# A change to a kernel

A Trainium2 kernel in Tile for eight cores. Each change is traced through the code before it is run; then its result is given, and at the end why.

## The inputs

From the reference program:

~~~python
kernel_name = 'mk_adj_preln_d4_adj_r2_604ab9'
~~~

The reference program's inputs, by name, type and shape, before any split over the cores:

~~~text
x: bfloat16 [4096, 128]
adj: bfloat16 [4096, 4096]
L0_gnn_W: bfloat16 [128, 128]
L0_gnn_b: bfloat16 [128]
L0_gnn_gamma: bfloat16 [128]
L0_gnn_beta: bfloat16 [128]
L1_gnn_W: bfloat16 [128, 128]
L1_gnn_b: bfloat16 [128]
L2_gnn_W: bfloat16 [128, 128]
L2_gnn_B: bfloat16 [128]
L2_gnn_mu: bfloat16 [1]
L2_gnn_sigma: bfloat16 [1]
L3_gnn_weight: bfloat16 [128, 128]
L3_gnn_bias: bfloat16 [128]
~~~

## The kernel

This version passes the check below.

~~~python
import math
from contextlib import ExitStack
import concourse.bass as bass
from concourse import mybir
BF = mybir.dt.bfloat16
F32 = mybir.dt.float32
ACT = mybir.ActivationFunctionType
ALU = mybir.AluOpType
AX = mybir.AxisListType
def input_shard_spec():
    a = ("core_a", "core_b", "hbm")
    return {"x": (a, None), "adj": (a, None)}
def kernel(tc, ins, outs):
    nc = tc.nc
    adj, out = ins["adj"], outs[0]
    G = [list(range(8))]
    with ExitStack() as es:
        pool = es.enter_context(tc.sbuf_pool(name="sb", bufs=1))
        st = es.enter_context(tc.sbuf_pool(name="st", bufs=3))
        ps = es.enter_context(tc.psum_pool(name="ps", bufs=2))
        def T(shape, dt, name, tag=None):
            return pool.tile(shape, dt, name=name, tag=tag or name)
        xn = T([128, 4, 128], BF, "xn")
        nc.sync.dma_start(out=xn[:], in_=ins["x"][:, :].rearrange("(p t) f -> p t f", t=4))
        W = [T([128, 128], BF, n) for n in ["L0_gnn_W", "L1_gnn_W", "L2_gnn_W", "L3_gnn_weight"]]
        nc.scalar.dma_start(out=W[0][:], in_=ins["L0_gnn_W"][:, :])
        b0 = T([128, 128], BF, "b0")
        nc.scalar.dma_start(out=b0[:], in_=bass.AP(ins["L0_gnn_b"], 0, [[0, 128], [1, 128]]))
        nc.scalar.preload_act_table_set("natural_log_exp_and_others")
        raw = [[T([128, 1024], BF, f"raw{t}{c}") for c in range(4)] for t in range(4)]
        adjv = adj[:, :].rearrange("(p t) c -> t p c", t=4)
        for t in range(4):
            for c in range(4):
                nc.sync.dma_start(out=raw[t][c][:], in_=adjv[t][:, c * 1024:(c + 1) * 1024])
        B2 = T([128, 128], BF, "B2")
        musg = T([128, 2], BF, "musg")
        cols = T([128, 3], BF, "cols")
        b3 = T([1, 128], BF, "b3")
        nc.sync.dma_start(out=musg[:, 0:1], in_=bass.AP(ins["L2_gnn_mu"], 0, [[0, 128], [1, 1]]))
        nc.sync.dma_start(out=musg[:, 1:2], in_=bass.AP(ins["L2_gnn_sigma"], 0, [[0, 128], [1, 1]]))
        for k, n in enumerate(["L0_gnn_gamma", "L0_gnn_beta", "L1_gnn_b"]):
            nc.sync.dma_start(out=cols[:, k:k + 1], in_=bass.AP(ins[n], 0, [[1, 128], [1, 1]]))
        for k, n in enumerate(["L1_gnn_W", "L2_gnn_W", "L3_gnn_weight"]):
            nc.sync.dma_start(out=W[k + 1][:], in_=ins[n][:, :])
        nc.sync.dma_start(out=B2[:], in_=bass.AP(ins["L2_gnn_B"], 0, [[0, 128], [1, 128]]))
        nc.sync.dma_start(out=b3[:], in_=bass.AP(ins["L3_gnn_bias"], 0, [[128, 1], [1, 128]]))
        pid = nc.vector.partition_id()
        wz = T([128, 512], BF, "wz")
        nc.vector.memset(wz[:], 0.0)
        ident = T([128, 128], BF, "ident")
        nc.gpsimd.memset(ident[:], 1.0)
        nc.gpsimd.affine_select(out=ident[:], in_=ident[:], pattern=[[-1, 128]], compare_op=ALU.is_equal,
                                fill=0.0, base=0, channel_multiplier=1)
        odiv = T([128, 1], BF, "odiv")
        nc.gpsimd.memset(odiv[:], 1.0 / 128)
        mhalf = T([128, 4], F32, "mhalf")
        nc.gpsimd.memset(mhalf[:], -0.5)
        tiny = T([128, 1], F32, "tiny")
        nc.gpsimd.memset(tiny[:], 1e-12)
        ones = T([128, 128], BF, "ones")
        nc.gpsimd.memset(ones[:], 1.0)
        onesf = T([128, 128], F32, "onesf")
        nc.gpsimd.memset(onesf[:], 1.0)
        cen = T([128, 128], BF, "cen")
        nc.vector.tensor_scalar(cen[:], ident[:], -1.0 / 128, None, ALU.add)
        nid = T([128, 128], BF, "nid")
        nc.vector.tensor_scalar(nid[:], ident[:], -1.0, 1.0, ALU.mult, ALU.add)
        at = [T([128, 32, 128], BF, f"at{b}") for b in range(4)]
        S = [T([128, 32, 128], BF, f"S{b}") for b in range(4)]
        bnst = T([128, 4, 6], F32, "bnst")
        bnall = T([128, 8, 24], F32, "bnall")
        ev0 = [e[:, h] for e in [T([128, 2, 8, 128], BF, f"ev0{h}", tag=f"evo{h}") for h in range(2)] for h in range(2)]
        def bcst(cc, s, dst, src):
            inc = cc.remote_dma_broadcast_einops(dst, src, remote_sem=s, repeat="R p f -> S p R f")
            cc.wait_inc(s, inc, acquire=[dst])
        def blk(b):
            return slice(b * 128, (b + 1) * 128)
        class Plan:
            now, act, aq, late = 0.0, 0.0, [], []
        P = Plan()
        P.aq, P.late = [], []
        def later(t, fn):
            P.late.append((t, len(P.late), fn))
        def flush(t):
            while True:
                due = [e for e in P.late if e[0] <= t]
                if due:
                    e = min(due)
                    P.late[P.late.index(e)] = (1e9, e[1], None)
                    e[2]()
                    continue
                if P.aq and max(P.act, P.aq[0][0]()) <= t:
                    ready, cost, fn = P.aq.pop(0)
                    P.act = max(P.act, ready()) + cost
                    fn(P.act)
                    continue
                break
        def until(ok):
            t = P.now
            while not ok():
                t += 0.1
                flush(t)
        def step(dt):
            P.now += dt
            flush(P.now)
        xT = T([128, 512], BF, "xT")
        res = [xT]
        def ln_blk(b, Wl, emit, tag="m", onact=False):
            lnp = ps.tile([128, 512], F32, name="lnp", tag=tag)
            xs = st.tile([128, 128], BF, name="xs")
            sq = st.tile([128, 128], BF, name="sq")
            hh = st.tile([128, 128], BF, name="hh")
            rst = st.tile([128, 1], F32, name="rst")
            rr = list(res)
            def p0():
                for k, r in enumerate(rr):
                    nc.tensor.matmul(lnp[:, 0:128], lhsT=cen[:], rhs=r[:, blk(b)], start=k == 0, stop=k == len(rr) - 1)
            def p1():
                if onact:
                    nc.scalar.activation(sq[:], lnp[:, 0:128], ACT.Square)
                    nc.scalar.activation(hh[:], lnp[:, 0:128], ACT.Relu)
                    return
                nc.vector.tensor_copy(xs[:], lnp[:, 0:128])
                nc.vector.tensor_tensor(sq[:], xs[:], xs[:], ALU.mult)
                nc.vector.tensor_scalar(hh[:], xs[:], 0.0, None, ALU.max)
            def p2():
                nc.tensor.matmul(lnp[:, 256:257], lhsT=sq[:], rhs=odiv[:], start=True, stop=True)
                nc.tensor.matmul(lnp[:, 128:256], lhsT=hh[:], rhs=Wl[:], start=True, stop=True)
            def p3():
                nc.vector.tensor_scalar(rst[:], lnp[:, 256:257], 1e-5, None, ALU.add)
                nc.gpsimd.tensor_tensor(rst[:], rst[:], mhalf[:, 0:1], ALU.pow)
            def p4():
                emit(lnp[:, 128:256], rst)
            return p0, p1, p2, p3, p4
        es.enter_context(tc.manual_schedule(engines={mybir.EngineType.PE, mybir.EngineType.DVE,
                                                     mybir.EngineType.Activation, mybir.EngineType.Pool}))
        colf = T([128, 3], F32, "colf")
        hb1 = T([128, 1], F32, "hb1")
        msf = T([128, 2], F32, "msf")
        gc = T([128, 4], F32, "gc")
        gd = T([128, 3], F32, "gd")
        def consts():
            nc.vector.tensor_copy(colf[:], cols[:])
            nc.vector.tensor_scalar(hb1[:], colf[:, 2:3], 0.5, None, ALU.mult)
            nc.vector.tensor_copy(msf[:], musg[:])
            nc.vector.reciprocal(gc[:, 0:1], msf[:, 0:1])
            nc.vector.tensor_scalar(gc[:, 1:2], gc[:, 0:1], 2.0, None, ALU.mult)
            nc.vector.tensor_tensor(gc[:, 2:3], msf[:, 1:2], msf[:, 1:2], ALU.mult)
            nc.vector.reciprocal(gc[:, 2:3], gc[:, 2:3])
            nc.vector.tensor_scalar(gc[:, 2:3], gc[:, 2:3], -0.5, None, ALU.mult)
            nc.vector.tensor_tensor(gc[:, 3:4], gc[:, 0:1], gc[:, 0:1], ALU.mult)
            nc.vector.tensor_tensor(gc[:, 3:4], gc[:, 3:4], gc[:, 2:3], ALU.mult)
            nc.vector.reciprocal(gd[:, 0:1], msf[:, 1:2])
            nc.vector.tensor_scalar(gd[:, 0:1], gd[:, 0:1], 0.5 ** 0.5, None, ALU.mult)
            nc.vector.tensor_scalar(gd[:, 2:3], gc[:, 3:4], math.log(2 / math.pi ** 0.5), None, ALU.add)
            nc.vector.scalar_tensor_tensor(gd[:, 1:2], gd[:, 0:1], -1.0, gc[:, 0:1], ALU.mult, ALU.mult)
        u = [T([128, 4096], F32, f"u{b}") for b in range(4)]
        flat = [[m[b][:].rearrange("p a b -> p (a b)") for b in range(4)] for m in (at, S)]
        def mask(b, h=2):
            sl = slice(0, 4096) if h == 2 else slice(h * 2048, h * 2048 + 2048)
            nc.vector.tensor_scalar(flat[1][b][:, sl], flat[0][b][:, sl], 0.5, None, ALU.is_lt)
            if h == 0:
                return
            d = flat[1][b][:, bass.ds(pid * 512 + b * 128, 128)]
            nc.vector.tensor_tensor(d, d, nid[:], ALU.mult)
        def lnop(b, h):
            sl = slice(h * 2048, (h + 1) * 2048)
            nc.scalar.activation(u[b][:, sl], flat[0][b][:, sl], ACT.Ln, bias=tiny[:])
        CH = 1024
        nmul = [0] * 16
        def chunk(m, k, n=1):
            b, c = divmod(k, 4)
            return m[b][:, c * CH:(c + n) * CH]
        def ebuf(k, n=1):
            b, c = divmod(k, 4)
            v = u[b][:].bitcast(BF).rearrange("p (c h x) -> p c h x", c=4, h=2)
            return v[:, c:c + n, 0, :]
        def uop(k, n=2):
            x = chunk(u, k, n)
            nc.scalar.activation(x, x, ACT.Exp, scale=-1.0)
        def qop(k):
            x = chunk(u, k)
            nc.vector.scalar_tensor_tensor(x, x, gc[:, 1:2], x, ALU.subtract, ALU.mult)
        def eop(k, n=2, gauss=False):
            x = chunk(u, k, n).rearrange("p (c x) -> p c x", c=n)
            if gauss:
                nc.scalar.activation(ebuf(k, n), x, ACT.Derivative_Erf, scale=gd[:, 0:1], bias=gd[:, 1:2])
            else:
                nc.scalar.activation(ebuf(k, n), x, ACT.Exp, scale=gc[:, 2:3], bias=gd[:, 2:3])
        def mul(k):
            s_ = chunk(flat[1], k)
            nc.vector.tensor_tensor(s_, s_, ebuf(k)[:, 0, :], ALU.mult)
            nmul[k] = 2
        def pmul(k, h):
            s_ = chunk(flat[1], k)[:, h * 512:(h + 1) * 512]
            nc.gpsimd.tensor_tensor(s_, s_, ebuf(k)[:, 0, h * 512:(h + 1) * 512], ALU.mult)
            nmul[k] += 1
        dn = T([128, 4], F32, "dn")
        d3 = T([128, 4], F32, "d3")
        d3m = T([128, 4], F32, "d3m")
        s0n = T([128, 4, 128], F32, "s0n")
        mine0 = [T([128, 128], BF, f"mine0{b}") for b in range(4)]
        dbc = T([128, 512], F32, "dbc")
        y0 = T([128, 512], F32, "y0")
        with tc.collective(replica_groups=G, shared_outs=ev0 + [bnall[:]], sems=5) as cc:
            def warm(n):
                wp = ps.tile([128, 512], F32, name="wp", tag="acc3", bufs=1)
                for _ in range(n):
                    nc.tensor.matmul(wp[:], lhsT=wz[:, 0:128], rhs=wz[:], start=True, stop=True)
            warm(6)
            xps = ps.tile([128, 512], BF, name="xps", tag="m")
            for t in range(4):
                nc.tensor.transpose(xps[:, blk(t)], xn[:, t, :], ident[:])
            nc.vector.tensor_copy(xT[:], xps[:])
            warm(2)
            lx = ps.tile([128, 512], F32, name="lnp", tag="m")
            nc.tensor.matmul(lx[:], lhsT=cen[:], rhs=xT[:], start=True, stop=True)
            sq0 = T([128, 512], BF, "sq0", tag="r1")
            hh0 = T([128, 512], BF, "hh0", tag="r2")
            rst0 = T([128, 4], F32, "rst0")
            nc.scalar.activation(sq0[:], lx[:], ACT.Square)
            nc.scalar.activation(hh0[:], lx[:], ACT.Relu)
            def tchunk(b, c):
                n = b * 4 + c
                tp = ps.tile([128, 8, 128], BF, name="tp", tag="m" if n >= 5 and n % 3 == 2 else "tp")
                for k in range(8):
                    rr, q = k // 4, k % 4
                    nc.tensor.transpose(tp[:, k, :], raw[b][c][:, rr * 512 + q:(rr + 1) * 512:4], ident[:])
                nc.vector.tensor_copy(at[b][:, c * 8:(c + 1) * 8, :], tp[:])
            def rchunk(b, c):
                for k in range(c * 8, c * 8 + 8):
                    nc.tensor.matmul(rsps[:, b:b + 1], lhsT=at[b][:, k, :], rhs=ones[:, 0:1], start=k == 0, stop=k == 31)
            def rsum(b):
                nc.vector.tensor_scalar(dn[:, b:b + 1], rsps[:, b:b + 1], 1e-6, None, ALU.add)
                nc.gpsimd.tensor_tensor(dn[:, b:b + 1], dn[:, b:b + 1], mhalf[:, 0:1], ALU.pow)
            def rsend(b):
                nc.vector.tensor_scalar(mine0[b][:], s0n[:, b, :], dn[:, b:b + 1], None, ALU.mult)
                bcst(cc, cc.sems[b], ev0[b], mine0[b][:])
            def rdiag(b):
                nc.gpsimd.tensor_scalar(dg[:, blk(b)], ident[:], dn[:, b:b + 1], None, ALU.mult)
            def rdbc(b):
                nc.tensor.matmul(dps[:, blk(b)], lhsT=onesf[:], rhs=dg[:, blk(b)], start=True, stop=True)
            def rd3():
                nc.vector.tensor_scalar(d3[:], rsps[:, 0:4], 1.0, 1e-30, ALU.add, ALU.max)
                nc.vector.tensor_scalar(d3m[:], rsps[:, 0:4], 1.0, 0.0, ALU.add, ALU.is_gt)
            acc = {}
            def unit0(q, b):
                if q == 0:
                    acc[b] = ps.tile([128, 128], F32, name=f"acc{b}", bufs=1)
                for r in range(8):
                    nc.tensor.matmul(acc[b][:], lhsT=ev0[q][:, r, :], rhs=at[b][:, r * 4 + q, :],
                                     start=q == 0 and r == 0, stop=q == 3 and r == 7)
            def lnh(b, h):
                P.act = max(P.act, 7.5 + 3.3 * b + 1.6 * h) + 1.9
                lnop(b, h)
            tchunk(0, 0)
            warm(1)
            pv0 = ps.tile([128, 512], F32, name="lnp", tag="m")
            for b in range(4):
                nc.tensor.matmul(pv0[:, b:b + 1], lhsT=sq0[:, blk(b)], rhs=odiv[:], start=True, stop=True)
            nc.vector.tensor_scalar(rst0[:], pv0[:, 0:4], 1e-5, None, ALU.add)
            nc.gpsimd.tensor_tensor(rst0[:], rst0[:], mhalf[:], ALU.pow)
            pw0 = ps.tile([128, 512], F32, name="lnp", tag="m")
            for b in range(4):
                nc.tensor.matmul(pw0[:, blk(b)], lhsT=hh0[:, blk(b)], rhs=W[0][:], start=True, stop=True)
            rsps = ps.tile([128, 512], F32, name="lnp", tag="m")
            dps = ps.tile([128, 512], F32, name="dps", tag="acc3", bufs=1)
            dg = T([128, 512], F32, "dg", tag="rn")
            units = {10: [(0, 0)], 11: [(0, 1)], 13: [(0, 2)], 14: [(1, 0)], 15: [(1, 1)]}
            for k in range(1, 18):
                b, c = divmod(k, 4)
                if k < 16:
                    tchunk(b, c)
                    if c % 2 == 1:
                        lnh(b, c // 2)
                if k == 3:
                    for j in range(4):
                        nc.vector.scalar_tensor_tensor(s0n[:, j, :], pw0[:, blk(j)], rst0[:, j:j + 1], b0[:], ALU.mult, ALU.add)
                b2, c2 = divmod(k - 2, 4)
                if k >= 2:
                    rchunk(b2, c2)
                    if c2 == 3:
                        rsum(b2)
                    if c2 == 0 and b2 > 0:
                        rsend(b2 - 1)
                    if c2 == 1 and b2 > 0:
                        rdiag(b2 - 1)
                    if c2 == 3 and b2 > 0:
                        rdbc(b2 - 1)
                    if k == 17:
                        nc.vector.tensor_copy(dbc[:, 0:384], dps[:, 0:384])
                for e in units.get(k, []):
                    unit0(*e)
                if k in (9, 13):
                    mask((k - 9) // 4)
            unit0(1, 2)
            rsend(3)
            rdiag(3)
            nc.scalar.preload_act_table_set("exp_and_others")
            for e in [(0, 3), (1, 3), (2, 0)]:
                unit0(*e)
            dps = ps.tile([128, 512], F32, name="lnp", tag="m")
            rdbc(3)
            nc.vector.tensor_copy(dbc[:, 384:512], dps[:, 384:512])
            rd3()
            consts()
            mask(2)
            for e in [(2, 1), (2, 2), (2, 3)]:
                unit0(*e)
            for b in range(4):
                unit0(3, b)
            for b in range(4):
                nc.vector.tensor_tensor(y0[:, blk(b)], acc[b][:], dbc[:, blk(b)], ALU.mult)
                if b > 0:
                    nc.vector.bn_stats(bnst[:, b - 1, :], y0[:, blk(b - 1)])
            nc.vector.bn_stats(bnst[:, 3, :], y0[:, blk(3)])
            bcst(cc, cc.sems[4], bnall[:], bnst[:].rearrange("p a b -> p (a b)"))
            nc.gpsimd.tensor_tensor(d3[:], d3[:], mhalf[:], ALU.pow)
            for k in range(0, 8, 2):
                uop(k)
            warm(12)
        ACTS = [(-1.0, "u", 8, 2), (-0.9, "u", 10, 2), (1.1, "u", 12, 2), (3.5, "u", 14, 1), (5.4, "e", 0, 2), (6.5, "u", 15, 1),
                (8.6, "e", 2, 2), (8.7, "e", 4, 2), (8.8, "e", 6, 1), (13.9, "e", 7, 1), (14.9, "e", 8, 1),
                (17.0, "g", 9, 1), (17.1, "g", 10, 2), (17.2, "g", 12, 2), (17.3, "g", 14, 2)]
        for t, o, k, n in ACTS:
            later(t, {"u": lambda k=k, n=n: uop(k, n), "e": lambda k=k, n=n: eop(k, n),
                      "g": lambda k=k, n=n: eop(k, n, True)}[o])
        for k, t in enumerate([-0.1, 0.0, 1.2, 2.4, 3.6, 6.2, 8.2, 9.8, 11.0]):
            later(t, lambda k=k: qop(k))
        for k in range(4):
            for h in range(2):
                later([7.7, 9.9, 11.2, 13.4][k] + 1.1 * h, lambda k=k, h=h: pmul(k, h))
        for k, t in zip(range(4, 16), [17.9, 18.5, 19.1, 19.6, 20.4, 20.9, 22.0, 22.6, 24.0, 24.6, 26.0, 26.6]):
            later(t, lambda k=k: mul(k))
        later(21.3, lambda: mask(3))
        later(1.0, lambda: nc.vector.tensor_tensor(d3[:], d3[:], d3m[:], ALU.mult))
        ev = [[T([128, 8, 128], BF, f"ev{l}{q}", tag=f"raw{l}{q}") for q in range(4)] for l in range(4)]
        ev4 = [T([128, 8, 2, 128], BF, f"ev4{h}", tag=f"evo{h}") for h in range(2)]
        mine = [[T([128, 128], BF, f"mine{l}{b}") for b in range(4)] for l in range(5)]
        with tc.collective(replica_groups=G, shared_outs=[e[:] for l in ev for e in l] + [e[:] for e in ev4], sems=20) as cc:
            sent = set()
            def send(l, b):
                sent.add((l, b))
                bcst(cc, cc.sems[l * 4 + b], ev[l][b][:], mine[l][b][:])
            ORDER = [(0, 0), (0, 1), (1, 0), (1, 1), (2, 0), (2, 1), (0, 2), (1, 2),
                     (3, 0), (3, 1), (2, 2), (3, 2), (0, 3), (1, 3), (2, 3), (3, 3)]
            UNIT = 0.53
            def agg(l, M, done):
                acc = [ps.tile([128, 128], F32, name=f"acc{b}", bufs=1) for b in range(4)]
                for q, b in ORDER:
                    until(lambda: (l, q) in sent )
                    for r in range(8):
                        nc.tensor.matmul(acc[b][:], lhsT=ev[l][q][:, r, :], rhs=M[b][:, r * 4 + q, :],
                                         start=q == 0 and r == 0, stop=q == 3 and r == 7)
                    step(UNIT)
                    if q == 3:
                        done(b, acc[b])
            mv = T([128, 2], F32, "mv")
            nc.vector.bn_aggr(mv[:], bnall[:].rearrange("p a b -> p (a b)"))
            ab = T([128, 2], F32, "ab")
            nc.vector.tensor_scalar(ab[:, 0:1], mv[:, 1:2], 1e-5, None, ALU.add)
            nc.gpsimd.tensor_tensor(ab[:, 0:1], ab[:, 0:1], mhalf[:, 0:1], ALU.pow)
            nc.vector.tensor_tensor(ab[:, 0:1], ab[:, 0:1], colf[:, 0:1], ALU.mult)
            nm = T([128, 1], F32, "nm")
            nc.vector.tensor_scalar(nm[:], mv[:, 0:1], -1.0, None, ALU.mult)
            nc.vector.scalar_tensor_tensor(ab[:, 1:2], nm[:], ab[:, 0:1], colf[:, 1:2], ALU.mult, ALU.add)
            r0 = T([128, 512], BF, "r0")
            res.append(r0)
            def scaled(l, b):
                def emit(pw, rst):
                    nc.vector.tensor_scalar(mine[l][b][:], pw, rst[:], None, ALU.mult)
                    send(l, b)
                return emit
            def relu_bn(b):
                if b % 2 == 0:
                    nc.scalar.activation(r0[:, blk(b)], y0[:, blk(b)], ACT.Relu, bias=ab[:, 1:2], scale=ab[:, 0:1])
                    return
                t0 = st.tile([128, 128], F32, name="t0")
                nc.vector.tensor_scalar(t0[:], y0[:, blk(b)], ab[:, 0:1], ab[:, 1:2], ALU.mult, ALU.add)
                nc.vector.tensor_scalar(r0[:, blk(b)], t0[:], 0.0, None, ALU.max)
            parts = {}
            parts = [ln_blk(b, W[1], scaled(0, b), "m" if b < 2 else "tp", True) for b in range(4)]
            relu_bn(0)
            relu_bn(1)
            parts[0][0]()
            parts[1][0]()
            parts[0][1]()
            relu_bn(2)
            relu_bn(3)
            warm(1)
            parts[0][2]()
            parts[0][3]()
            parts[1][1]()
            parts[2][0]()
            parts[1][2]()
            parts[1][3]()
            parts[3][0]()
            warm(1)
            parts[2][1]()
            parts[0][4]()
            parts[2][2]()
            parts[2][3]()
            warm(1)
            parts[3][1]()
            parts[1][4]()
            parts[3][2]()
            parts[3][3]()
            parts[2][4]()
            parts[3][4]()
            warm(3)
            P.now = 0.0
            flush(P.now)
            def at_time(t):
                P.now = max(P.now, t)
                flush(P.now)
            def silu(dst, a):
                th = st.tile([128, 128], F32, name="th")
                nc.scalar.activation(th[:], a[:], ACT.Tanh, bias=hb1[:], scale=0.5)
                zb = st.tile([128, 128], F32, name="zb")
                nc.vector.tensor_scalar(zb[:], a[:], colf[:, 2:3], 0.5, ALU.add, ALU.mult)
                nc.vector.scalar_tensor_tensor(dst, th[:], 1.0, zb[:], ALU.add, ALU.mult)
            x1 = T([128, 512], BF, "x1")
            def l1a(b, a):
                silu(x1[:, blk(b)], a)
                def rest():
                    pw = ps.tile([128, 128], F32, name="pw", tag="tp")
                    nc.tensor.matmul(pw[:], lhsT=x1[:, blk(b)], rhs=W[1][:], start=True, stop=True)
                    nc.vector.tensor_copy(mine[1][b][:], pw[:])
                    send(1, b)
                later(P.now + 1.0, rest)
            agg(0, at, l1a)
            r1 = T([128, 512], BF, "r1")
            res.append(r1)
            def chain(b, Wl, emit, t, tag='m'):
                p = ln_blk(b, Wl, emit, tag)
                later(t, p[0])
                later(t + 0.2, p[1])
                later(t + 0.7, p[2])
                later(t + 0.8, p[3])
                later(t + 1.6, p[4])
            def l1b(b, a):
                silu(r1[:, blk(b)], a)
                def emit(pw, rst):
                    nc.vector.scalar_tensor_tensor(mine[2][b][:], pw, rst[:], B2[:], ALU.mult, ALU.add)
                    send(2, b)
                chain(b, W[2], emit, P.now + 1.0)
            agg(1, at, l1b)
            r2 = T([128, 512], BF, "r2")
            res.append(r2)
            def l2(b, a):
                nc.vector.tensor_scalar(r2[:, blk(b)], a[:], math.pi ** 0.5 / 2, None, ALU.mult)
                def emit(pw, rst):
                    nc.vector.tensor_scalar(mine[3][b][:], pw, rst[:], d3[:, b:b + 1], ALU.mult, ALU.mult)
                    send(3, b)
                chain(b, W[3], emit, P.now + 0.5)
            acc = [ps.tile([128, 128], F32, name=f"acc{b}", bufs=1) for b in range(4)]
            rn = T([128, 4, 128], F32, "rn")
            rdone = set()
            def resid(b):
                rdone.add(b)
                pr = ps.tile([128, 512], F32, name="lnp", tag="m")
                for k, r in enumerate(res):
                    nc.tensor.matmul(pr[:, 0:128], lhsT=r[:, blk(b)], rhs=ident[:], start=k == 0, stop=False)
                nc.tensor.matmul(pr[:, 0:128], lhsT=ones[0:1, :], rhs=b3[:], start=False, stop=True)
                nc.vector.tensor_copy(rn[:, b, :], pr[:, 0:128])
            outv = out[:, :].rearrange("(r p h b) f -> h p r (b f)", r=8, h=2, b=2, p=128)
            po = {}
            def l2unit(js, b, first, last):
                until(lambda: all((2, q) in sent for q in {j % 4 for j in js}) and all(nmul[4 * b + c] == 2 for c in {j // 8 for j in js}))
                for n, j in enumerate(js):
                    nc.tensor.matmul(acc[b][:], lhsT=ev[2][j % 4][:, j // 4, :], rhs=S[b][:, j, :],
                                     start=first and n == 0, stop=last and n == 7)
                step(UNIT)
                if last:
                    l2(b, acc[b])
                    later(P.now + 2.5, lambda: resid(b))
            def l3unit(q, b):
                until(lambda: (3, q) in sent)
                if q == 0:
                    po[b] = ps.tile([128, 128], F32, name=f"po{b}", tag=f"acc{b}" if b < 2 else "tp", bufs=1 if b < 2 else 2)
                if q == 3:
                    nc.tensor.matmul(po[b][:], lhsT=ident[:], rhs=mine[3][b][:], start=False, stop=False)
                for r in range(8):
                    nc.tensor.matmul(po[b][:], lhsT=at[b][:, r * 4 + q, :], rhs=ev[3][q][:, r, :],
                                     start=q == 0 and r == 0, stop=q == 3 and r == 7)
                step(UNIT)
                if q == 3:
                    until(lambda: b in rdone)
                    nc.vector.scalar_tensor_tensor(mine[4][b][:], po[b][:], d3[:, b:b + 1], rn[:, b, :], ALU.mult, ALU.add)
                    bcst(cc, cc.sems[16 + b], ev4[b // 2][:, :, b % 2, :], mine[4][b][:])
                    if b % 2:
                        nc.sync.dma_start(out=outv[b // 2], in_=ev4[b // 2][:].rearrange("p r b f -> p r (b f)"))
            def qj(q):
                return [r * 4 + q for r in range(8)]
            for q in range(4):
                if q == 3:
                    at_time(21.2)
                l2unit(qj(q), 0, q == 0, q == 3)
            for q in range(4):
                l2unit(qj(q), 1, q == 0, q == 3)
            at_time(23.9)
            for q in range(4):
                l2unit(qj(q), 2, q == 0, q == 3)
            for h in range(4):
                if h == 2:
                    at_time(27.5)
                l2unit(range(h * 8, h * 8 + 8), 3, h == 0, h == 3)
            at_time(31.0)
            for q in range(4):
                for b in range(4):
                    l3unit(q, b)
            flush(1e7)
~~~

## The check

Each version is built for the chip and then run in the instruction-level simulator with its race detector on. The run must end, and the outputs must be finite and agree with the reference within bounds. A version can fail by a data race, a semaphore race, a deadlock, NaN or inf, wrong values, a read of memory that it has not written, or a refusal by the build. The simulator fills memory that was never written with NaN and refuses most reads of bytes that still belong to an earlier tile. Tile gives a tile its slot at its first write; tiles of one tag take their slots in the order in which the code first writes them, while other ready work may be reordered; a deadlock over slots is found when the kernel is built.

## Change 1, to the kernel above

~~~diff
--- before.py
+++ after.py
@@ -159,7 +159,7 @@
         def mask(b, h=2):
             sl = slice(0, 4096) if h == 2 else slice(h * 2048, h * 2048 + 2048)
             nc.vector.tensor_scalar(flat[1][b][:, sl], flat[0][b][:, sl], 0.5, None, ALU.is_lt)
-            if h == 0:
+            if h == 1:
                 return
             d = flat[1][b][:, bass.ds(pid * 512 + b * 128, 128)]
             nc.vector.tensor_tensor(d, d, nid[:], ALU.mult)
@@ -296,6 +296,7 @@
             unit0(1, 2)
             rsend(3)
             rdiag(3)
+            mask(2)
             nc.scalar.preload_act_table_set("exp_and_others")
             for e in [(0, 3), (1, 3), (2, 0)]:
                 unit0(*e)
@@ -304,7 +305,7 @@
             nc.vector.tensor_copy(dbc[:, 384:512], dps[:, 384:512])
             rd3()
             consts()
-            mask(2)
+            mask(3, 1)
             for e in [(2, 1), (2, 2), (2, 3)]:
                 unit0(*e)
             for b in range(4):
@@ -318,21 +319,21 @@
             nc.gpsimd.tensor_tensor(d3[:], d3[:], mhalf[:], ALU.pow)
             for k in range(0, 8, 2):
                 uop(k)
+            mask(3, 0)
             warm(12)
-        ACTS = [(-1.0, "u", 8, 2), (-0.9, "u", 10, 2), (1.1, "u", 12, 2), (3.5, "u", 14, 1), (5.4, "e", 0, 2), (6.5, "u", 15, 1),
-                (8.6, "e", 2, 2), (8.7, "e", 4, 2), (8.8, "e", 6, 1), (13.9, "e", 7, 1), (14.9, "e", 8, 1),
-                (17.0, "g", 9, 1), (17.1, "g", 10, 2), (17.2, "g", 12, 2), (17.3, "g", 14, 2)]
+        ACTS = [(-1.0, "u", 8, 2), (-0.9, "u", 10, 2), (1.1, "u", 12, 2), (3.5, "u", 14, 1), (5.4, "e", 0, 1), (6.5, "e", 1, 1),
+                (7.0, "u", 15, 1), (8.6, "e", 2, 2), (8.7, "e", 4, 2), (8.8, "e", 6, 1), (13.9, "e", 7, 1), (15.0, "e", 8, 1),
+                (16.0, "e", 9, 1), (17.1, "g", 10, 2), (17.2, "g", 12, 2), (17.3, "g", 14, 2)]
         for t, o, k, n in ACTS:
             later(t, {"u": lambda k=k, n=n: uop(k, n), "e": lambda k=k, n=n: eop(k, n),
                       "g": lambda k=k, n=n: eop(k, n, True)}[o])
-        for k, t in enumerate([-0.1, 0.0, 1.2, 2.4, 3.6, 6.2, 8.2, 9.8, 11.0]):
+        for k, t in enumerate([-0.1, 0.0, 1.2, 2.4, 6.2, 8.2, 9.8, 11.0, 12.0, 13.0]):
             later(t, lambda k=k: qop(k))
-        for k in range(4):
+        for k in range(6):
             for h in range(2):
-                later([7.7, 9.9, 11.2, 13.4][k] + 1.1 * h, lambda k=k, h=h: pmul(k, h))
-        for k, t in zip(range(4, 16), [17.9, 18.5, 19.1, 19.6, 20.4, 20.9, 22.0, 22.6, 24.0, 24.6, 26.0, 26.6]):
+                later([6.7, 8.0, 10.0, 12.0, 14.4, 16.6][k] + 1.1 * h, lambda k=k, h=h: pmul(k, h))
+        for k, t in zip(range(6, 16), [18.0, 18.1, 18.2, 18.9, 20.0, 20.1, 21.4, 22.0, 22.6, 22.7]):
             later(t, lambda k=k: mul(k))
-        later(21.3, lambda: mask(3))
         later(1.0, lambda: nc.vector.tensor_tensor(d3[:], d3[:], d3m[:], ALU.mult))
         ev = [[T([128, 8, 128], BF, f"ev{l}{q}", tag=f"raw{l}{q}") for q in range(4)] for l in range(4)]
         ev4 = [T([128, 8, 2, 128], BF, f"ev4{h}", tag=f"evo{h}") for h in range(2)]
@@ -427,7 +428,7 @@
                     nc.tensor.matmul(pw[:], lhsT=x1[:, blk(b)], rhs=W[1][:], start=True, stop=True)
                     nc.vector.tensor_copy(mine[1][b][:], pw[:])
                     send(1, b)
-                later(P.now + 1.0, rest)
+                later(P.now + (2.0 if b == 2 else 1.0), rest)
             agg(0, at, l1a)
             r1 = T([128, 512], BF, "r1")
             res.append(r1)
@@ -492,20 +493,19 @@
                         nc.sync.dma_start(out=outv[b // 2], in_=ev4[b // 2][:].rearrange("p r b f -> p r (b f)"))
             def qj(q):
                 return [r * 4 + q for r in range(8)]
-            for q in range(4):
-                if q == 3:
+            l2unit(qj(0), 0, True, False)
+            until(lambda: (2, 3) in sent)
+            P.now = max(P.now, 19.5)
+            for q, b in [(1, 0), (2, 0), (0, 1), (1, 1), (2, 1), (3, 0), (3, 1)]:
+                if q == 3 and b == 0:
                     at_time(21.2)
-                l2unit(qj(q), 0, q == 0, q == 3)
-            for q in range(4):
-                l2unit(qj(q), 1, q == 0, q == 3)
-            at_time(23.9)
+                l2unit(qj(q), b, q == 0, q == 3)
+            at_time(22.3)
             for q in range(4):
                 l2unit(qj(q), 2, q == 0, q == 3)
             for h in range(4):
-                if h == 2:
-                    at_time(27.5)
                 l2unit(range(h * 8, h * 8 + 8), 3, h == 0, h == 3)
-            at_time(31.0)
+            at_time(28.0)
             for q in range(4):
                 for b in range(4):
                     l3unit(q, b)
~~~

### Trace

1. The diff, in order.
- `mask`: the early return moves from `h == 0` to `h == 1`. It touches S[b] and the diagonal slice at `pid * 512 + b * 128`.
- `mask(2)` moves up to after `rdiag(3)`. `mask(3)` is split into `mask(3, 1)` after `consts()` and `mask(3, 0)` before `warm(12)`, and the late one at 21.3 goes.
- ACTS: "e" 0 is split into 0 and 1, u15 moves to 7.0, e8 to 15.0, and chunk 9 changes from "g" to "e" at 16.0.
- The qop times become a list of ten.
- pmul now covers chunks 0..5, and mul covers 6..15 with new times.
- `l1a`: `rest` for b == 2 is delayed to 2.0.
- The l2unit order for b = 0, 1 is interleaved, and the `at_time` values change.
- No semaphore, pool tag, tile shape or space changes.

2. The mask halves. Is the diagonal product applied to written bytes? `mask(3, 1)` writes columns 2048..4095 and returns. `mask(3, 0)` writes 0..2047 and then multiplies `d`. The offset is pid*512+384, so 384 for pid 0, 1920 for pid 3, 2432 for pid 4 and 3968 for pid 7. Each 128-wide slice lies inside one half, and both halves are written by then. The last trip ends at column 4096, in bounds. Every at[3] chunk is written by `tchunk(3, 3)` at k = 15, before any of these calls. `mask(2)` needs at[2], complete at k = 11. Both read and write SBUF bf16 as before.

3. How the late list runs. `P.aq` is never appended to, so `flush` only executes entries of `P.late`. It takes `min(due)`, smallest time first, then insertion index. All ACTS, qop, pmul and mul entries are inserted before the first flush. Among them, emission order is therefore exactly time order, whatever `t` flush is called with. PE, DVE, Activation and Pool are under `manual_schedule`, and Tile derives dependencies from the traced order, so an operation emitted earlier reads the older contents.

4. uop before qop. Chunks 0..7 get uop at the end of the first collective. 8, 9 come at -1.0; 10, 11 at -0.9; 12, 13 at 1.1; 14 at 3.5; 15 at 7.0. The first qop on 8 is at 12.0 and on 9 at 13.0. Chunk 15 at 7.0 precedes "g" 14, n=2, at 17.3. No uop comes late.

5. qop before eop. `for k, t in enumerate([-0.1, 0.0, 1.2, 2.4, 6.2, 8.2, 9.8, 11.0, 12.0, 13.0])` gives k0 -0.1, k1 0.0, k2 1.2, k3 2.4, k4 6.2, k5 8.2, k6 9.8, k7 11.0, k8 12.0, k9 13.0. The old entry 3.6 is gone, so every index from 4 on has moved one time later.
- e0 at 5.4 follows -0.1, and e1 at 6.5 follows 0.0.
- e2,3 at 8.6 follow 1.2 and 2.4.
- e4,5 at 8.7 follow 6.2 and 8.2.
- e6 is `(8.8, "e", 6, 1)`, while qop(6) is at 9.8. The eop comes first. Under the old list qop(6) was at 8.2, ahead of 8.8.
- e7 at 13.9 follows 11.0, e8 at 15.0 follows 12.0, and e9 at 16.0 follows 13.0.
- Chunks 10..15 use "g", which needs no qop.

Chunk 6 alone is out of order.

6. What chunk 6 then holds. Does anything restore it? At 8.8, `eop(6)` applies `Exp` with `scale=gc[:, 2:3], bias=gd[:, 2:3]` to plain u, and writes 1024 bf16 into `ebuf(6)`. That is the first 2048 bytes of the chunk's 4096, so the first 512 fp32 words become pairs of bf16. At 9.8, `qop(6)` reads those bytes as fp32, computes `(x - gc1) * x` and writes all 1024 words as fp32. At 18.0, `mul(6)` reads `ebuf(6)[:, 0, :]` as 1024 bf16 values, which are the two halves of 512 fp32 words. No second eop on chunk 6 exists. Tile orders the three operations as traced, so this is no race and no unwritten read.

7. The size of the error. The upper half-words are q values of the wrong input. The lower half-words are rounded mantissa bits of a product, read as bf16 exponents. If those bits are close to uniform, about 1 in 256 low halves has an all-ones exponent, which is inf or NaN. There are 128 × 512 low halves per core, hence some 256 of them. Roughly a quarter of the low halves would also exceed 1e19. `nc.vector.tensor_tensor(s_, s_, ebuf(k)[:, 0, :], ALU.mult)` does not screen them: a mask of 0 times NaN or inf is NaN.

8. Where it goes. Chunk 6 is b = 1, c = 2, that is j = 16..23 of S[1]. `l2unit(qj(q), 1, ...)` includes r = 4, 5 of every q, so acc[1] sums these values. `l2` copies the sums to r2, and `chain` squares them in `tensor_tensor(sq[:], xs[:], xs[:], ALU.mult)`. Values past 1e19 overflow to inf there. `pow` of inf to -0.5 gives 0, and inf times 0 is NaN. The result reaches mine[3][1], is broadcast by `send(3, b)`, and enters every core's `po`.

9. pmul and mul against their eop. pmul 0 at 6.7 follows 5.4; 1 at 8.0 follows 6.5; 2 and 3 at 10.0 and 12.0 follow 8.6; 4 and 5 at 14.4 and 16.6 follow 8.7. mul 8 at 18.2 follows 15.0, 9 at 18.9 follows 16.0, and 10 at 20.0 follows 17.1. mul 14 at 22.6 follows 17.3. The operands stay in SBUF, which is legal for Pool.

10. The L2 order and PSUM. `first` and `last` still fall on q 0 and q 3 for b = 0, 1, 2 and on h 0 and h 3 for b = 3, and each acc has its own tag. Per b, starts and stops remain single. With at_time(21.2), chain 0 begins near 22.23 and ends at 23.83, and chain 1 runs 22.76 to 24.36. `resid(0)` at 24.23 takes the "m" slot that chain 0 has released. Chain 2 starts near 24.92, after `resid(1)` at 24.76. Each slot's last reader is emitted before its next writer, so no slot cycle appears.

11. The waits. `until(lambda: (2, 3) in sent)` flushes forward until the chain for b = 3 emits. That chain is already queued by `l1b`, so the loop ends. The delay of `rest` for b = 2 only shifts send (1, 2), and the `until` in `agg` covers it.

12. Weighing. The one fault is chunk 6: eop at 8.8 before qop at 9.8, certain on every schedule. The build and the ordering should go through, so the run should reach the data. The bytes read as weights are split fp32 words, so NaN or inf is likeliest. Merely finite wrong values would follow only if the input made the low mantissa bits tame. The forecast is a failure with NaN or inf.

Verdict before the run: it produces NaN or inf (chance of passing: 3 in 100).

### Result

The version produced NaN or inf.

~~~text
concourse.bass_interp.WorkerFailure: Worker process crashed during simulation: 1 (exit code 1), 2 (exit code 1), 3 (exit code 1), 4 (exit code 1), 5 (exit code 1), 6 (exit code 1), 7 (exit code 1), 8 (exit code 1)
Worker 1 raised bass_rust.NonfiniteError: u1_201 has 3 nan elements, 0.002288818359375%
(The other workers' errors are in this exception's `raised`, and on stderr.)
~~~

## Trying a fix

Steps 5 and 6 found it. The message names `u1_201`, the tile of chunk 6; 3 NaN in 0.002288818359375% means a view of 131072 elements, one chunk's 128 x 1024. `eop(6)` must follow `qop(6)` at 9.8; moving it keeps the new Vector times.

~~~diff
--- before.py
+++ after.py
@@ -323,5 +323,5 @@
             warm(12)
         ACTS = [(-1.0, "u", 8, 2), (-0.9, "u", 10, 2), (1.1, "u", 12, 2), (3.5, "u", 14, 1), (5.4, "e", 0, 1), (6.5, "e", 1, 1),
-                (7.0, "u", 15, 1), (8.6, "e", 2, 2), (8.7, "e", 4, 2), (8.8, "e", 6, 1), (13.9, "e", 7, 1), (15.0, "e", 8, 1),
+                (7.0, "u", 15, 1), (8.6, "e", 2, 2), (8.7, "e", 4, 2), (9.9, "e", 6, 1), (13.9, "e", 7, 1), (15.0, "e", 8, 1),
                 (16.0, "e", 9, 1), (17.1, "g", 10, 2), (17.2, "g", 12, 2), (17.3, "g", 14, 2)]
         for t, o, k, n in ACTS:
~~~

Chunk 6 now gets `uop`, then `qop` at 9.8, `eop` at 9.9 and `mul` at 18.0, so the bf16 values read are those `Exp` wrote. All other chunks already keep this order. The entry moves only within the traced Activation order and takes no slot or semaphore. The failing version was built and ran, so a slot deadlock is unlikely; a fault later than the NaN could still have been hidden. Chance of passing: 93 in 100.

The patched version passed the check.

The pass confirms that emitting `eop(6)` after `qop(6)` is enough; nothing else that the check watches fails behind it (the patched version was not run on a chip). The patch cures the fault: `mul(6)` now reads what `Exp` wrote. It gives up only the earlier traced place of that one entry. The try's "moves only within the traced Activation order" is not right: no other Activation instruction is emitted between 8.8 and 9.9, so the order on that engine stays the same. The entry moves past `qop(6)`, a Vector instruction, and so now depends on it. Moving `qop(6)` before 8.8 would be another place to mend, untested.

## Why change 1 failed

The deciding rule comes from the code: `flush` emits due entries by time, and Tile keeps the dependencies of the order in which it traces them. It cannot know that `qop` should feed `eop`, so a wrong order is simply a different program. Before the change `qop(6)` at 8.2 preceded `(8.8, "e", 6, 1)`, and that gap in times was all that protected it. On a chip the same instructions would compute garbage weights for block 1, so a chip would be harmed too (not run).

The trace in hindsight. The forecast was right. Steps 5 and 6 decided it, and they hold.

Step 7's "some 256" rested on a guess of uniform low bits and counted inf with NaN; the message reports 3 NaN elements.

Step 10 is false in "chain 0 begins near 22.23". Five steps of 0.53 from 19.5 reach 22.15, so `at_time(21.2)` does nothing. Chain 0 runs 23.18 to 24.78, chain 1 23.71 to 25.31, `resid(0)` is at 25.18, `resid(1)` at 25.71, and chain 2 starts at 25.83. Its order conclusion survives.

Step 8's path to the outputs was not reached: the check stopped at u1. Its "inf times 0 is NaN" also does not follow for merely large values: in the arithmetic alone the overflowed square makes `rst` 0, and `emit` multiplies that by `pw`, which gives 0 unless `pw` itself is not finite. NaN weights would have carried through the sums without that detour.

The pass of the patched version settles the doubts about masks, slots and waits as far as the simulator goes.

To carry over. When an edit drops or inserts an entry in a time list paired with indices by `enumerate`, recompute every later index's time and compare it with each producer and consumer of that index in the other lists, above all where an in-place operation and a bitcast share the bytes.
